# A change to a kernel

A Trainium2 kernel in raw Bass. Each change is traced through the code before it is run; then its result is given, and at the end why.

## The inputs

From the reference program:

~~~python
kernel_name = 'mk_decoder_preln_d2_seqx_r8_6e50c3'
~~~

The reference program's inputs, by name, type and shape:

~~~text
x: float32 [2, 256, 512]
ctx_4096: float32 [2, 512, 512]
L0_attn_wq: float32 [512, 512]
L0_attn_wk: float32 [512, 16]
L0_attn_wv: float32 [512, 16]
L0_attn_wo: float32 [512, 512]
L0_xattn_x1_scale: float32 [1]
L0_xattn_x1_zp: float32 [1]
L0_xattn_x2_scale: float32 [1]
L0_xattn_x2_zp: float32 [1]
L0_ffn_W_base: float32 [512, 512]
L0_ffn_b_base: float32 [512]
L0_ffn_W_router: float32 [8, 512]
L0_ffn_A: float32 [8, 16, 512]
L0_ffn_B: float32 [8, 512, 16]
L1_attn_wq: float32 [512, 512]
L1_attn_bq: float32 [512]
L1_attn_wk: float32 [512, 512]
L1_attn_bk: float32 [512]
L1_attn_wv: float32 [512, 512]
L1_attn_bv: float32 [512]
L1_attn_wl: float32 [512, 512]
L1_attn_bl: float32 [512]
L1_xattn_Wq: float32 [1536, 512]
L1_xattn_Wk: float32 [384, 512]
L1_xattn_Wv: float32 [384, 512]
L1_xattn_Wo: float32 [512, 1536]
L1_ffn_W_org: float32 [512, 512]
L1_ffn_lora_down: float32 [8, 512, 64]
L1_ffn_lora_up: float32 [8, 64, 512]
L1_ffn_lora_keys: float32 [8, 128]
L1_ffn_Wq: float32 [128, 512]
~~~

## The kernel

This version passes the check below. Parts that the changes do not touch are left out, as marked.

~~~python
from contextlib import ExitStack
import math
import concourse.bass as bass
from concourse import mybir
F32 = mybir.dt.float32
F32R = mybir.dt.float32r
BF16 = mybir.dt.bfloat16
ALU = mybir.AluOpType
ACT = mybir.ActivationFunctionType
AX = mybir.AxisListType.X
HEADS1 = "p (h t) -> p h t"
D = 512
B = 2
T = 256
P = 128
NI = T // P
C = D // P
NH, HD = 32, 16
NG = P // 4
KV, GQ, XD = 4, 4, 96
CTX = 512
SX = CTX + T
E0, R0 = 8, 16
E1, R1 = 8, 64
EPS = 1e-5
BIG = 2.0 ** 100
ROUND = 12582912.0
SX_SCALE = 1.0 / math.sqrt(XD)
ITEMS = [("wq0", 4, 512, 0), ("wkv0", 4, 32, 1), ("ctxn0", 4, 512, None), ("ctxn1", 4, 512, None), ("wo0", 4, 512, 2),
# ... lines 30 to 33 left out
ITEMS += [("wdown", 4, 512, 1), ("worg", 4, 512, 2), ("wup", 4, 512, 0)]
LOW_ON_VECTOR = ("wq0", "wk1")
ITEM = {name: k for k, (name, _, _, _) in enumerate(ITEMS)}
SCHEDULE = [("norm", 0, 0), ("turn", 0, 0), ("w", "wq0"), ("norm", 0, 1), ("w", "wkv0"), ("consts",), ("qkv0", 0), ("turn", 0, 1), ("qkv0", 1),
            ("ctxq", 0), ("w", "wo0"), ("smax0", 0), ("mrow0", 0),
            ("att0", 0, 1, 0, 8), ("mrow0", 1), ("att0", 0, 1, 8, 9), ("ctxq", 1), ("att0", 1, None, 0, 2), ("last0", 0), ("att0", 1, None, 2, 4), ("out0", 0), ("norm", 1, 0), ("att0", 1, None, 4, 5), ("turn", 1, 0),
            ("quant", 0), ("norm", 2, 0), ("att0", 1, None, 5, 7), ("turn", 2, 0), ("w", "wbase"), ("att0", 1, None, 7, 9),
            ("w", "wexp"), ("last0", 1), ("ffn0a", 0), ("out0", 1), ("w", "wexpb"), ("ffn0b", 0), ("norm", 1, 1), ("turn", 1, 1), ("quant", 1),
# ... lines 42 to 81 left out
def program(nc, dram, out, counts, schedule):
    found, total, sems = {}, {}, {}
    ctx = ExitStack()
    def semaphore(kind):
        if kind not in sems:
            sems[kind] = ctx.enter_context(nc.semaphore(kind))
        return sems[kind]
    def ev(kind, *key, by=1):
        total[kind] = total.get(kind, 0) + by
        found[(kind, *key)] = total[kind]
        return semaphore(kind), by
    def on(kind, *key):
        return semaphore(kind), counts.get((kind, *key), 1)
    def so_far(kind):
        return semaphore(kind), total[kind]
    place, banks_of = {}, {}
    def bank(pe, ring, key, *drains):
        n = banks_of.get(id(ring), 0)
        banks_of[id(ring)] = n + 1
        tile, readers = ring[n % len(ring)]
        for reader in readers:
            pe.wait_ge(*on(*reader))
        readers[:] = drains
        place[key] = tile
        return tile
    with ctx:
        def sb(name, shape, dt=F32):
            return ctx.enter_context(nc.sbuf_tensor(name, shape, dt))
        X = sb("X", [P, B * NI, D])
        H = sb("H", [P, NI, D])
        HH = sb("HH", [P, B, C, T], F32R)
        HL = sb("HL", [P, B, C, T], F32R)
        at = (nc.sbuf_base + 31) // 32 * 32
        STK = sb("STK", [P, 16384], F32R)
        ARENA = nc.alloc_sbuf_tensor_at("ARENA", [P, 16384], F32, offset=at)
        STAGE = [sb(f"stage{n}", [P, 2048]) for n in range(2)]
        WH = [sb(f"WH{n}", [P, 2048], F32R) for n in range(3)]
        WL = [sb(f"WL{n}", [P, 2048], F32R) for n in range(3)]
        PTS = sb("PTS", [P, 3072])
        PT = [PTS[:, n * 1536:(n + 1) * 1536] for n in range(2)]
        VX = sb("VX", [P, 5184])
        SG = sb("SG", [P, 2048], F32R)
        ON = sb("ON", [P, 1024])
        KS0 = sb("KS0", [P, B, T], F32R)
        KL0 = sb("KL0", [HD, B, T], F32R)
        V0 = sb("V0", [P, B, NI, 3 * HD])
        ONE0 = sb("ONE0", [P, 3 * HD])
        MT = sb("MT", [NH, T], F32R)
        MX = sb("MX", [P, B, NI, NH])
        NMX = sb("NMX", [P, B, 4, NI * 8])
# ... lines 132 to 139 left out
        var = sb("var", [P, NI])
        rstd = sb("rstd", [P, NI])
        minushalf = sb("minushalf", [P, NI])
        sc = sb("sc", [P, 16])
# ... lines 144 to 147 left out
        keys_t = sb("keys_t", [P, E1])
        wqx = sb("wqx", [P, C, P])
        ringA = [(ctx.enter_context(nc.psum_tensor(f"psA{n}", [P, 512], F32)), []) for n in range(5)]
        ringB = [(ctx.enter_context(nc.psum_tensor(f"psB{n}", [P, 512], F32)), []) for n in range(3)]
        ring1 = ringA[0:4]
        rings1 = [[ringB[0]], [ringB[1]], [ringB[2]], [ringA[4]]]
        def q2n(b):
            return VX[:, b * 1024:(b + 1) * 1024].bitcast(BF16).rearrange("p (c n) -> p c n", c=C)
        def corr(b):
            return VX[:, 2048 + b * 512:2560 + b * 512]
        bias0 = VX[:, 3072:3584]
        def q1t(b):
            return VX[:, 3584 + b * 512:4096 + b * 512].bitcast(BF16).rearrange("p (c t) -> p c t", c=C)
# ... lines 161 to 163 left out
        def hv(b, s):
            o = b * 2048 + s * 1024
            return STK[:, o:o + 1024].rearrange("p (c t) -> p c t", c=C)
        def nat1(n):
            return ARENA[:, 4096 + n * 1024:5120 + n * 1024]
        def tok1(b, n, i):
            o = 6144 + b * 4096 + n * 2048 + i * 1024
            return ARENA[:, o:o + 1024]
        def vnat1(i):
            return PTS[:, 2048 + i * 512:2560 + i * 512]
        def probs1(r):
            return PTS[:, r * 512:(r + 1) * 512]
        def turned1(r):
            return ARENA[:, 14336 + r * 512:14848 + r * 512]
        def val1(b, i):
            o = 2328 + (2 * b + i) * 544
            return VX[:, o:o + 544]
        def heads1(ap):
            return ap.rearrange(HEADS1, t=32)
        def vx(b):
            return VX[:, b * 2328:(b + 1) * 2328].rearrange("p (s k d) -> p s k d", s=6, k=KV)
        def qs0(b):
            return STK[:, b * 8192:(b + 1) * 8192].rearrange("p (h t) -> p h t", h=NH)
        def kx(b, half):
            o = b * 6144 + half * 3072
            return STK[:, o:o + 3072].rearrange("p (k s) -> p k s", k=KV)
        LAG4 = 2
        def slot4(st):
            return PT[st // 3][:, st % 3 * 512:(st % 3 + 1) * 512].rearrange("p (h q) -> p h q", h=2)
        def qx(n, half):
            o = 12288 + (n % 2) * 2048 + half * 1024
            return STK[:, o:o + 1024].rearrange("p (h t) -> p h t", h=GQ)
        sg4 = SG[:, :].rearrange("p (s m t) -> p s m t", s=2, m=C)
        sg3 = SG[:, 0:1536].rearrange("p (s c t) -> p s c t", s=2, c=3)
        sgh = SG[:, 0:512].rearrange("p (s t) -> p s t", s=2)
        expand = ON[0:1, 0:D]
        ROWS0 = 4 * HD + 1
        def half0(t, g):
            o = HD if g % 2 == 0 else 0
            return t[..., o:o + 2 * HD]
        def item(name):
            _, r, c, slot = ITEMS[ITEM[name]]
            return tuple(w[slot][:, 0:r * c].rearrange("p (r c) -> p r c", r=r) for w in (WH, WL))
        def plain(ap):
            return ap.bitcast(F32)
        last_use = {"wq0": ("p_v0", 1), "wkv0": ("p_v0", 1), "wo0": ("p_y", "out0", 1, 1), "wbase": ("p_y", "ffn0", 1, 1),
# ... lines 210 to 215 left out
        scratch0 = nc.dram_tensor("scratch0", (B, 2, D, T), F32, kind="Internal").ap()
# ... lines 217 to 220 left out
        def _(pe):
            def split_mm(o, sh, sl, mh, ml, first, last):
                pe.matmul(o, sh, mh, start=first, stop=False)
                pe.matmul(o, sh, ml, start=False, stop=False)
                return pe.matmul(o, sl, mh, start=False, stop=last)
            def scores0(pe, b, n):
                if n == 0:
                    pe.wait_ge(*on("consts"))
                    pe.wait_ge(*on("d_zero0"))
                    pe.wait_ge(*on(f"d_q0_{b}"))
                    pe.wait_ge(*on(f"d_k0_{b}"))
                i, g = (0, n) if n < 8 else (1, n - 8)
                per = 4 // (i + 1)
                t = bank(pe, ringA, ("s0", b, n), ("m0", b, n))
                tv = t[:, :].rearrange("p (h k) -> p h k", h=per)
                pe.matmul(tv[:, :, i * P:(i + 1) * P], identb[:, :], mask_s[:, :].unsqueeze(1).broadcast_to([P, per, P]),
                          start=True, stop=False, skip_group_check=True)
                for j in range(per):
                    last = pe.matmul(tv[:, j, :], qs0(b)[0:ROWS0, g * per + j, i * P:(i + 1) * P], KS0[0:ROWS0, b, 0:(i + 1) * P],
                                     start=False, stop=True, skip_group_check=True)
                last.then_inc(*ev("p_s0", b, n))
            def scores4(pe, kv, b, n):
                i, h, j = n // 8, n // 2 % 4, n % 2
                if n == 0:
                    pe.wait_ge(*on("q4_low", kv, b, 1))
                    pe.wait_ge(*on("kx_low", "kvlat", b, 2))
                    if kv == KV - 1:
                        pe.wait_ge(*on("d_kxp", "kvlat", 1))
                if n == 6:
                    pe.wait_ge(*on("d_q4p", kv, b))
                t = bank(pe, ringA, ("s4", kv, b, n), ("m4", kv, b, n))
                pe.matmul(t[:, 0:384], qx(2 * kv + b, 0)[0:XD, h, i * P:(i + 1) * P], kx(b, 0)[0:XD, kv, j * 384:(j + 1) * 384],
                          start=True, stop=True).then_inc(*ev("p_s4", kv, b, n))
# ... lines 254 to 269 left out
            for step in schedule:
# ... lines 271 to 282 left out
                            for c in range(C):
                                last = pe.transpose(t[:, c * P:(c + 1) * P], H[:, i, c * P:(c + 1) * P], ident[:, :])
                        last.then_inc(*ev("p_hT", s, b, i))
                elif what == "qkv0":
                    b, = k
                    pe.wait_ge(*on("h_low", 0, b, NI - 1))
                    wh, wl = (pe.wait_ge(*on("split_v", "wq0")), item("wq0"))[1]
                    for mp in range(2):
                        t = bank(pe, ringA, ("q0", b, mp), ("q0_low", b, mp))
                        for j in range(2):
                            m = 2 * mp + j
                            for c in range(C):
                                last = split_mm(t[:, j * T:(j + 1) * T], wh[:, c, m * P:(m + 1) * P], wl[:, c, m * P:(m + 1) * P],
                                                HH[:, b, c, :], HL[:, b, c, :], c == 0, c == C - 1)
                        last.then_inc(*ev("p_q0", b, mp))
                    pe.wait_ge(*on("split", "wkv0"))
                    wh, wl = item("wkv0")
                    t = bank(pe, ringA, ("k0", b), ("k0_low", b))
# ... lines 301 to 307 left out
                                            wh[:, c, HD:2 * HD], wl[:, c, HD:2 * HD], c == 0, c == C - 1)
                    last.then_inc(*ev("p_v0", b))
                elif what == "smax0":
                    b, = k
                    for n in range(24):
                        scores0(pe, b, n)
                elif what == "mrow0":
                    b, = k
# ... lines 316 to 319 left out
                    last.then_inc(*ev("p_mr0", b))
                elif what == "att0":
                    b, other, g0, g1 = k
                    pe.wait_ge(*on(f"d_m0_{b}"))
                    pe.wait_ge(*on("v0_out", b))
                    for g in range(g0, g1):
                        if g < NH // 4:
                            if other is not None:
                                for n in range(3 * g, 3 * g + 3):
                                    scores0(pe, other, n)
                            for j in range(2):
                                t = bank(pe, ringA, ("t0", b, g, j), ("e0", b, g, j))
                                tv = t[:, :].rearrange("p (h q) -> p h q", h=2)
                                pe.matmul(tv[:, :, 0:P], identb[:, :], mask_t[:, :].unsqueeze(1).broadcast_to([P, 2, P]),
# ... lines 334 to 500 left out
                    def values4(s):
                        hp, st = divmod(s, 6)
                        pt = slot4(st)
                        pe.wait_ge(*on("e4", kv, b, s))
                        for i in range(NI):
                            for j in range(2):
                                h = 2 * hp + j
                                last = pe.matmul(place[("o4", kv, b, i)][:, h * (XD + 1):(h + 1) * (XD + 1)], pt[:, j, i * P:(i + 1) * P], vx(b)[:, st, kv, :],
                                                 start=s == 0 and j == 0, stop=st == 5, skip_group_check=True)
                        last.then_inc(*ev("p_o4", kv, b, s))
# ... lines 511 to 589 left out
        def _(act):
            def high0(act, b, c):
                act.wait_ge(*on("p_v0", b))
                act.wait_ge(*on("normed0", b, c))
                act.activation(HH[:, b, c, :], on0, ACT.Copy).then_inc(*ev("ot0_high", b, c))
            for step in schedule:
                what, *k = step
                if what == "w":
# ... lines 598 to 601 left out
                    if before:
                        act.wait_ge(*on(*last_use[ITEMS[before[-1]][0]]))
                    act.wait_ge(*on(f"d_stage{n % 2}", name))
                    act.activation(WH[slot][:, 0:r * c], STAGE[n % 2][:, 0:r * c], ACT.Copy).then_inc(*ev("split_high", name))
                elif what == "turn":
                    s, b = k
                    for i in range(NI):
                        act.wait_ge(*on("p_hT", s, b, i))
                        t = place[("hT", s, b, i)]
                        if s == 1:
                            act.activation(q1t(b)[:, :, i * P:(i + 1) * P], t[:, 0:256].bitcast(BF16).rearrange("p (c t) -> p c t", c=C),
                                           ACT.Copy).then_inc(*ev("q1T", b, i))
                        else:
                            act.activation(HH[:, b, :, i * P:(i + 1) * P], t[:, :].rearrange("p (c t) -> p c t", c=C),
                                           ACT.Copy).then_inc(*ev("h_high", s, b, i))
                elif what == "qkv0":
                    b, = k
                    if b:
                        act.wait_ge(*on("d_w0_0"))
                    for mp in range(2):
                        act.wait_ge(*on("p_q0", b, mp))
                        act.activation(sg4[:, 0, 2 * mp:2 * mp + 2, :], place[("q0", b, mp)][:, :].rearrange("p (m t) -> p m t", m=2),
                                       ACT.Copy).then_inc(*ev("q0_high", b, mp))
                    act.wait_ge(*on("p_k0", b))
                    act.wait_ge(*on("consts_v"))
                    act.activation(KS0[0:HD, b, :], place[("k0", b)][0:HD, 0:T], ACT.Copy).then_inc(*ev("k0_high", b))
                elif what == "mrow0":
                    b, = k
                    act.wait_ge(*on("p_mr0", b))
                    if b:
                        act.wait_ge(*on("d_m0_0"))
                    act.activation(MT[:, :], place[("mr0", b)][0:NH, 0:T], ACT.Copy, scale=-1.0).then_inc(*ev("mrow0", b))
                elif what == "att0":
                    b, other, g0, g1 = k
# ... lines 636 to 732 left out
        def _(dve):
            def link(ins):
                ins.then_inc(*ev("v_step"))
                dve.wait_ge(semaphore("v_step"), total["v_step"])
            def maxima0(dve, b, n):
                i, g = (0, n) if n < 8 else (1, n - 8)
                per = 4 // (i + 1)
                dve.wait_ge(*on("p_s0", b, n))
                dve.tensor_reduce(MX[:, b, i, g * per:(g + 1) * per], place[("s0", b, n)][:, :].rearrange("p (h k) -> p h k", h=per),
                                  AX, ALU.max).then_inc(*ev("m0", b, n))
            def normed0(dve, b, c):
                dve.wait_ge(*on("p_o0", b, 2 * c + 1))
                if b or c:
                    dve.wait_ge(*so_far("normed0"))
                    dve.wait_ge(*so_far("ot0_low"))
                t = place[("o0", b, c)]
                link(dve.reciprocal(rsum0, t[:, T:2 * T]))
                dve.tensor_tensor(out=on0, in0=t[:, 0:T], in1=rsum0, op=ALU.mult).then_inc(*ev("normed0", b, c))
            def low0(dve, b, c):
                dve.wait_ge(*on("ot0_high", b, c))
                low(HL[:, b, c, :], on0, HH[:, b, c, :], ("ot0_low", b, c))
            def maxima4(dve, kv, b, n0, n1):
                if n0 == 0 and (kv or b):
                    dve.wait_ge(*on("p_mr4", *UNITS4[2 * kv + b - 1]))
                for n in range(n0, n1):
                    dve.wait_ge(*on("p_s4", kv, b, n))
                    dve.tensor_reduce(small[:, n:n + 1], place[("s4", kv, b, n)][:, 0:384], AX, ALU.max).then_inc(*ev("m4", kv, b, n))
                if n1 == 16:
                    dve.wait_ge(*on("m4", kv, b, 15))
                    dve.tensor_reduce(small[:, 16:24], small[:, 0:16].rearrange("p (g j) -> p g j", j=2), AX, ALU.max).then_inc(*ev("m4s", kv, b))
            def low(o, t, high, key):
                dve.tensor_tensor(out=o, in0=t, in1=plain(high), op=ALU.subtract).then_inc(*ev(*key))
# ... lines 765 to 767 left out
            dve.memset(ONE0[:, 0:HD], 0.0)
            dve.memset(ONE0[:, HD:2 * HD], 1.0)
            dve.memset(ONE0[:, 2 * HD:3 * HD], 0.0)
            dve.memset(plain(MT[:, :]), 0.0)
            dve.memset(onesb[:, :], 1.0)
            dve.memset(plain(KS0[:, :, :]), 1.0).then_inc(*ev("consts_v"))
            dve.wait_ge(*on("d_sc"))
            link(dve.reciprocal(sc[:, 4:5], sc[:, 0:1]))
            link(dve.reciprocal(sc[:, 5:6], sc[:, 2:3]))
            link(dve.tensor_scalar(sc[:, 6:7], sc[:, 1:2], -128.0, None, ALU.add))
            link(dve.tensor_scalar(sc[:, 7:8], sc[:, 3:4], -128.0, None, ALU.add))
            link(dve.tensor_tensor(out=sc[:, 8:9], in0=sc[:, 0:1], in1=sc[:, 2:3], op=ALU.mult))
            link(dve.tensor_scalar(sc[:, 9:10], sc[:, 6:7], sc[:, 8:9], -1.0, ALU.mult, ALU.mult))
            link(dve.tensor_scalar(sc[:, 10:11], sc[:, 9:10], sc[:, 7:8], -float(CTX), ALU.mult, ALU.mult))
            link(dve.tensor_scalar(sc[:, 11:12], sc[:, 7:8], -1.0, None, ALU.mult))
            for step in schedule:
                what, *k = step
                if what == "w" and k[0] in LOW_ON_VECTOR:
                    name, = k
                    n = ITEM[name]
                    _, r, c, slot = ITEMS[n]
                    dve.wait_ge(*on("split_high", name))
                    dve.tensor_tensor(out=WL[slot][:, 0:r * c], in0=STAGE[n % 2][:, 0:r * c], in1=plain(WH[slot][:, 0:r * c]),
                                      op=ALU.subtract).then_inc(*ev("split_v", name))
                elif what == "norm":
                    s, b = k
                    if s == 0:
                        dve.wait_ge(*on(f"d_x{b}"))
                    for i in range(NI):
                        last = dve.bn_stats(stats[:, i, :], X[:, 2 * b + i, :])
                    link(last)
                    if s or b:
                        dve.wait_ge(*so_far("h"))
# ... lines 801 to 803 left out
                    dve.tensor_scalar(var[:, :], mv[:, :, 1], EPS, None, ALU.add).then_inc(*ev("var", s, b))
# ... lines 805 to 821 left out
                elif what == "turn":
                    s, b = k
                    if s != 1:
# ... lines 825 to 832 left out
                        if s == 5:
                            link(dve.tensor_tensor(out=small[:, 32:36], in0=small[:, 24:28], in1=small[:, 28:32], op=ALU.add))
                            dve.tensor_scalar(small[:, 32:36], small[:, 32:36], 1.0 / T, None, ALU.mult).then_inc(*ev("mean", b))
                elif what == "qkv0":
                    b, = k
                    for mp in range(2):
                        dve.wait_ge(*on("p_q0", b, mp))
                        dve.wait_ge(*on("q0_high", b, mp))
                        low(sg4[:, 1, 2 * mp:2 * mp + 2, :], place[("q0", b, mp)][:, :].rearrange("p (m t) -> p m t", m=2),
                            sg4[:, 0, 2 * mp:2 * mp + 2, :], ("q0_low", b, mp))
                    dve.wait_ge(*on("k0_high", b))
                    low(KL0[:, b, :], place[("k0", b)][0:HD, 0:T], KS0[0:HD, b, :], ("k0_low", b))
                    dve.wait_ge(*on("p_v0", b))
                    dve.tensor_copy(V0[:, b, :, HD:2 * HD], place[("v0", b)][:, 0:2 * HD].rearrange("p (i d) -> p i d", i=NI)).then_inc(*ev("v0_out", b))
                elif what == "smax0":
                    b, = k
                    for n in range(24):
                        maxima0(dve, b, n)
                elif what == "att0":
                    b, other, g0, g1 = k
# ... lines 853 to 877 left out
                    dve.tensor_scalar(q2n(b).rearrange("p c n -> p (c n)"), st[:, :], ROUND, ROUND + 128.0, ALU.add, ALU.subtract).then_inc(*ev("q2", b))
# ... lines 879 to 963 left out
                    def top(r):
                        dve.wait_ge(*on("p_s1", b, 2 * half + 1))
                        dve.tensor_reduce(NMX[:, b, r, :], place[("s1", b, r)][:, :].rearrange("p (g k) -> p g k", k=32),
                                          AX, ALU.max, negate=True).then_inc(*ev("top1", b, r))
                    def sub(r):
                        dve.wait_ge(*on("top1", b, r))
                        if b:
                            dve.wait_ge(*on("turned1", 0, r))
                        dve.tensor_tensor(out=probs1(r).rearrange("p (g k) -> p g k", k=32), in0=place[("s1", b, r)][:, :].rearrange("p (g k) -> p g k", k=32),
                                          in1=NMX[:, b, r, :].unsqueeze(2).broadcast_to([P, NI * 8, 32]), op=ALU.add).then_inc(*ev("sub1", b, r))
                    def turned(r):
                        dve.wait_ge(*on("e1", b, r))
                        if b:
                            dve.wait_ge(*on("p_o1", 0, 3))
                        dve.transpose(turned1(r), probs1(r)).then_inc(*ev("turned1", b, r))
# ... lines 979 to 1078 left out
        def _(pool):
            def load(n):
                if n >= len(ITEMS):
                    return
                name, r, c, _ = ITEMS[n]
                if n >= 2:
                    before, _, _, slot = ITEMS[n - 2]
                    pool.wait_ge(*(on("q2", int(before[-1])) if slot is None else on("split_v" if before in LOW_ON_VECTOR else "split", before)))
                pool.dma_start(STAGE[n % 2][:, 0:r * c].rearrange("p (r c) -> p r c", r=r),
                               dram[name].rearrange("(r p) c -> p r c", p=P)).then_inc(*ev(f"d_stage{n % 2}", name, by=16))
            load(0)
            load(1)
# ... lines 1091 to 1094 left out
            pool.memset(minushalf[:, :], -0.5).then_inc(*ev("minushalf"))
            pool.wait_ge(*on("minushalf"))
            loaded = 2
            for step in schedule:
                what, *k = step
                if what == "consts":
                    pool.memset(identb[:, :], 0.0)
                    pool.memset(mask_s[:, :], 0.0)
                    pool.memset(mask_t[:, :], 0.0)
# ... lines 1104 to 1107 left out
                    pool.affine_select(out=mask_t[:, :], in_=mask_t[:, :], compare_op=ALU.is_ge, fill=-BIG, base=0, pattern=[[1, P]], channel_multiplier=-1)
                    pool.affine_select(out=tri[:, :, :], in_=tri[:, :, :], compare_op=ALU.is_gt, fill=0.0, base=0,
                                       pattern=[[1, E0], [-1, E0]], channel_multiplier=0).then_inc(*ev("consts"))
                elif what == "w":
                    name, = k
                    n = ITEM[name]
                    _, r, c, slot = ITEMS[n]
# ... lines 1115 to 1144 left out
                elif what == "p1" and k[1] == 2:
                    b, _, i = k
                    pool.wait_ge(*on("d_bias1"))
                    pool.wait_ge(*on("vflat1", b, i))
                    pool.tensor_tensor(out=vnat1(i), in0=vnat1(i), in1=bias1v, op=ALU.add).then_inc(*ev("vnat1", b, i))
                elif what == "norm":
                    s, b = k
                    pool.wait_ge(*on("var", s, b))
                    pool.tensor_tensor(out=rstd[:, :], in0=var[:, :], in1=minushalf[:, :], op=ALU.pow).then_inc(*ev("rstd", s, b))
        @block.sync
        def _(sp):
            sp.dma_start(X[:, 0:2, :], dram["x"][0:T, :].rearrange("(i p) d -> p i d", p=P)).then_inc(*ev("d_x0", by=16))
            sp.dma_start(sc[:, 0:4], dram["scales"].partition_broadcast(P)).then_inc(*ev("d_sc", by=16))
            sp.dma_start(X[:, 2:4, :], dram["x"][T:2 * T, :].rearrange("(i p) d -> p i d", p=P)).then_inc(*ev("d_x1", by=16))
            sp.dma_start(bias0, dram["bias0"].partition_broadcast(P)).then_inc(*ev("d_bias0", by=16))
            sp.dma_start(keys_t[:, :], dram["keys"]).then_inc(*ev("d_mix", by=16))
            sp.dma_start(wqx[:, :, :], dram["wqx"].rearrange("(c p) k -> p c k", p=P)).then_inc(*ev("d_mix", by=16))
            sp.wait_ge(*on("consts_v"))
            sp.dma_start(plain(STK[4 * HD:ROWS0, :]).rearrange("p (n t) -> p n t", t=T), plain(MT[0:1, :]).unsqueeze(1).broadcast_to([1, B * NH, T])
                         ).then_inc(*ev("d_zero0", by=16))
            for step in schedule:
                what, *k = step
                if what == "qkv0":
                    b, = k
                    sp.wait_ge(*on("q0_high", b, 1))
                    sp.wait_ge(*on("q0_low", b, 1))
                    sp.dma_start(scratch0[b].rearrange("s (m p) t -> p s m t", p=P), plain(SG[:, :]).rearrange("p (s m t) -> p s m t", s=2, m=C)
                                 ).then_inc(*ev(f"d_w0_{b}", by=16))
                    sp.wait_ge(*on("k0_low", b))
                    sp.dma_start(plain(KS0[HD:2 * HD, b, :]), plain(KS0[0:HD, b, :])).then_inc(*ev(f"d_k0_{b}", by=16))
                    for row in (2, 3):
                        sp.dma_start(plain(KS0[row * HD:(row + 1) * HD, b, :]), plain(KL0[:, b, :])).then_inc(*ev(f"d_k0_{b}", by=16))
                    sp.wait_ge(*on(f"d_w0_{b}"))
                    for row, half in enumerate((0, 1, 0, 1)):
                        sp.dma_start(plain(qs0(b)[row * HD:(row + 1) * HD, :, :]), scratch0[b, half].rearrange("(h d) t -> d h t", d=HD)
                                     ).then_inc(*ev(f"d_q0_{b}", by=16))
                elif what == "mrow0":
                    b, = k
                    sp.wait_ge(*on("mrow0", b))
                    sp.dma_start(plain(qs0(b)[4 * HD:ROWS0, :, :]), plain(MT[:, :])).then_inc(*ev(f"d_m0_{b}", by=16))
                elif what == "quant" and k[0] == 1:
                    sp.wait_ge(*on("p_y", "quant", 1, 1))
                    sp.wait_ge(*on("corr", 1))
                    sp.dma_start(VX[:, 0:3 * D], dram["biases1"].partition_broadcast(P)).then_inc(*ev("d_bias1", by=16))
                elif what == "kk":
                    of, b, m = k
# ... lines 1191 to 1218 left out
def kernel(**inputs):
    import numpy as np
    def packed(w):
        heads = w.reshape(D, 4, XD)
        return np.concatenate([np.concatenate([heads[:, m], heads[:, 3, 32 * m:32 * m + 32]], axis=1) for m in range(3)], axis=1)
# ... lines 1224 to 1244 left out
    def build(counts):
        nc = bacc.Bacc("TRN2", target_bir_lowering=False, num_devices=1, dynamic_dma_scratch_size=8192)
        dram = {k: nc.dram_tensor(f"in_{k}", arrays[f"in_{k}"].shape, mybir.dt.from_np(arrays[f"in_{k}"].dtype), kind="ExternalInput").ap() for k in t}
        out = nc.dram_tensor("out_0", (B * T, D), F32, kind="ExternalOutput").ap()
        return nc, program(nc, dram, out, counts, SCHEDULE)
    _, counts = build({})
    nc, _ = build(counts)
# ... lines 1252 to 1254 left out
~~~

## The check

Each version is built for the chip and then run in the instruction-level simulator with its race detector on. The run must end, and the outputs must be finite and agree with the reference within bounds. A version can fail by a data race, a semaphore race, a deadlock, NaN or inf, wrong values, a read of memory that it has not written, or a refusal by the build. The simulator fills memory that was never written with NaN and refuses most reads of bytes that still belong to an earlier tile. The race detector takes semaphore waits and drains, with what follows from them, as order. Queue order serves between TensorE's matmuls and transposes, except in the row-tile case below; on another engine it does not order a compute instruction's write after an earlier compute instruction's read, whatever the distance. It also counts as data races, when nothing orders them, two engines on one PSUM bank and 32-partition quadrant, reads included; two matmuls from different row tiles of one tiling mode into one bank and quadrant; and two Pool instructions in which different Q7 cores both read or both write the same 16 partitions, the cores being counted from each operand's start partition. A wait on an engine's compute instruction covers its earlier compute instructions. Most reads of SBUF or PSUM bytes last written under another tensor's name are refused, padding included.

## Change 1, to the kernel above

~~~diff
--- before.py
+++ after.py
@@ -34,8 +34,9 @@
 ITEMS += [("wdown", 4, 512, 1), ("worg", 4, 512, 2), ("wup", 4, 512, 0)]
 LOW_ON_VECTOR = ("wq0", "wk1")
 ITEM = {name: k for k, (name, _, _, _) in enumerate(ITEMS)}
-SCHEDULE = [("norm", 0, 0), ("turn", 0, 0), ("w", "wq0"), ("norm", 0, 1), ("w", "wkv0"), ("consts",), ("qkv0", 0), ("turn", 0, 1), ("qkv0", 1),
-            ("ctxq", 0), ("w", "wo0"), ("smax0", 0), ("mrow0", 0),
+SCHEDULE = [("norm", 0, 0), ("w", "wq0"), ("turn", 0, 0), ("norm", 0, 1), ("w", "wkv0"), ("consts",),
+            ("q0", 0, 0), ("q0", 0, 1), ("kv0", 0), ("turn", 0, 1), ("q0", 1, 0), ("ctxq", 0), ("smax0", 0, 0, 4), ("q0", 1, 1), ("smax0", 0, 8, 16),
+            ("kv0", 1), ("smax0", 0, 4, 8), ("w", "wo0"), ("smax0", 0, 16, 24), ("mrow0", 0),
             ("att0", 0, 1, 0, 8), ("mrow0", 1), ("att0", 0, 1, 8, 9), ("ctxq", 1), ("att0", 1, None, 0, 2), ("last0", 0), ("att0", 1, None, 2, 4), ("out0", 0), ("norm", 1, 0), ("att0", 1, None, 4, 5), ("turn", 1, 0),
             ("quant", 0), ("norm", 2, 0), ("att0", 1, None, 5, 7), ("turn", 2, 0), ("w", "wbase"), ("att0", 1, None, 7, 9),
             ("w", "wexp"), ("last0", 1), ("ffn0a", 0), ("out0", 1), ("w", "wexpb"), ("ffn0b", 0), ("norm", 1, 1), ("turn", 1, 1), ("quant", 1),
@@ -197,7 +198,9 @@
         sg3 = SG[:, 0:1536].rearrange("p (s c t) -> p s c t", s=2, c=3)
         sgh = SG[:, 0:512].rearrange("p (s t) -> p s t", s=2)
         expand = ON[0:1, 0:D]
-        ROWS0 = 4 * HD + 1
+        ROWS0 = 6 * HD
+        TOP0 = 2 * HD
+        SETS0 = ((0, 0), (HD, 1), (4 * HD, 0), (5 * HD, 1))
         def half0(t, g):
             o = HD if g % 2 == 0 else 0
             return t[..., o:o + 2 * HD]
@@ -226,9 +229,11 @@
             def scores0(pe, b, n):
                 if n == 0:
                     pe.wait_ge(*on("consts"))
-                    pe.wait_ge(*on("d_zero0"))
-                    pe.wait_ge(*on(f"d_q0_{b}"))
+                    pe.wait_ge(*on("zero0", b))
                     pe.wait_ge(*on(f"d_k0_{b}"))
+                if n in (0, 4):
+                    pe.wait_ge(*on(f"d_q0_{b}_{n // 4}"))
+                    pe.wait_ge(*on(f"d_qa0_{b}_{n // 4}"))
                 i, g = (0, n) if n < 8 else (1, n - 8)
                 per = 4 // (i + 1)
                 t = bank(pe, ringA, ("s0", b, n), ("m0", b, n))
@@ -283,18 +288,22 @@
                             for c in range(C):
                                 last = pe.transpose(t[:, c * P:(c + 1) * P], H[:, i, c * P:(c + 1) * P], ident[:, :])
                         last.then_inc(*ev("p_hT", s, b, i))
-                elif what == "qkv0":
-                    b, = k
-                    pe.wait_ge(*on("h_low", 0, b, NI - 1))
-                    wh, wl = (pe.wait_ge(*on("split_v", "wq0")), item("wq0"))[1]
-                    for mp in range(2):
-                        t = bank(pe, ringA, ("q0", b, mp), ("q0_low", b, mp))
-                        for j in range(2):
-                            m = 2 * mp + j
-                            for c in range(C):
-                                last = split_mm(t[:, j * T:(j + 1) * T], wh[:, c, m * P:(m + 1) * P], wl[:, c, m * P:(m + 1) * P],
-                                                HH[:, b, c, :], HL[:, b, c, :], c == 0, c == C - 1)
-                        last.then_inc(*ev("p_q0", b, mp))
+                elif what == "q0":
+                    b, mp = k
+                    if mp == 0:
+                        pe.wait_ge(*on("h_low", 0, b, NI - 1))
+                    wh, wl = item("wq0")
+                    t = bank(pe, ringA, ("q0", b, mp), ("q0_low", b, mp))
+                    for j in range(2):
+                        m = 2 * mp + j
+                        for c in range(C):
+                            if b == 0 and m == 0:
+                                pe.wait_ge(*on("split_v", "wq0", c))
+                            last = split_mm(t[:, j * T:(j + 1) * T], wh[:, c, m * P:(m + 1) * P], wl[:, c, m * P:(m + 1) * P],
+                                            HH[:, b, c, :], HL[:, b, c, :], c == 0, c == C - 1)
+                    last.then_inc(*ev("p_q0", b, mp))
+                elif what == "kv0":
+                    b, = k
                     pe.wait_ge(*on("split", "wkv0"))
                     wh, wl = item("wkv0")
                     t = bank(pe, ringA, ("k0", b), ("k0_low", b))
@@ -308,8 +317,8 @@
                                             wh[:, c, HD:2 * HD], wl[:, c, HD:2 * HD], c == 0, c == C - 1)
                     last.then_inc(*ev("p_v0", b))
                 elif what == "smax0":
-                    b, = k
-                    for n in range(24):
+                    b, n0, n1 = k
+                    for n in range(n0, n1):
                         scores0(pe, b, n)
                 elif what == "mrow0":
                     b, = k
@@ -320,13 +329,14 @@
                     last.then_inc(*ev("p_mr0", b))
                 elif what == "att0":
                     b, other, g0, g1 = k
-                    pe.wait_ge(*on(f"d_m0_{b}"))
-                    pe.wait_ge(*on("v0_out", b))
                     for g in range(g0, g1):
                         if g < NH // 4:
                             if other is not None:
                                 for n in range(3 * g, 3 * g + 3):
                                     scores0(pe, other, n)
+                            if g == 0:
+                                pe.wait_ge(*on(f"d_m0_{b}"))
+                                pe.wait_ge(*on("v0_out", b))
                             for j in range(2):
                                 t = bank(pe, ringA, ("t0", b, g, j), ("e0", b, g, j))
                                 tv = t[:, :].rearrange("p (h q) -> p h q", h=2)
@@ -602,6 +612,10 @@
                     if before:
                         act.wait_ge(*on(*last_use[ITEMS[before[-1]][0]]))
                     act.wait_ge(*on(f"d_stage{n % 2}", name))
+                    if name == "wq0":
+                        for j in range(r):
+                            act.activation(WH[slot][:, j * c:(j + 1) * c], STAGE[n % 2][:, j * c:(j + 1) * c], ACT.Copy).then_inc(*ev("split_high", name, j))
+                        continue
                     act.activation(WH[slot][:, 0:r * c], STAGE[n % 2][:, 0:r * c], ACT.Copy).then_inc(*ev("split_high", name))
                 elif what == "turn":
                     s, b = k
@@ -614,17 +628,24 @@
                         else:
                             act.activation(HH[:, b, :, i * P:(i + 1) * P], t[:, :].rearrange("p (c t) -> p c t", c=C),
                                            ACT.Copy).then_inc(*ev("h_high", s, b, i))
-                elif what == "qkv0":
-                    b, = k
+                elif what == "q0":
+                    b, mp = k
+                    act.wait_ge(*on("p_q0", b, mp))
                     if b:
-                        act.wait_ge(*on("d_w0_0"))
-                    for mp in range(2):
-                        act.wait_ge(*on("p_q0", b, mp))
-                        act.activation(sg4[:, 0, 2 * mp:2 * mp + 2, :], place[("q0", b, mp)][:, :].rearrange("p (m t) -> p m t", m=2),
-                                       ACT.Copy).then_inc(*ev("q0_high", b, mp))
+                        act.wait_ge(*on(f"d_w0_0_{mp}"))
+                    act.activation(sg4[:, 0, 2 * mp:2 * mp + 2, :], place[("q0", b, mp)][:, :].rearrange("p (m t) -> p m t", m=2),
+                                   ACT.Copy).then_inc(*ev("q0_high", b, mp))
+                elif what == "kv0":
+                    b, = k
                     act.wait_ge(*on("p_k0", b))
                     act.wait_ge(*on("consts_v"))
                     act.activation(KS0[0:HD, b, :], place[("k0", b)][0:HD, 0:T], ACT.Copy).then_inc(*ev("k0_high", b))
+                    for mp in range(2):
+                        act.wait_ge(*on(f"d_w0_{b}_{mp}"))
+                        for row, half in SETS0[2:4]:
+                            act.dma_start(plain(qs0(b)[row:row + HD, 16 * mp:16 * mp + 16, :]),
+                                          scratch0[b, half, 2 * mp * P:2 * (mp + 1) * P].rearrange("(h d) t -> d h t", d=HD)
+                                          ).then_inc(*ev(f"d_qa0_{b}_{mp}", by=16))
                 elif what == "mrow0":
                     b, = k
                     act.wait_ge(*on("p_mr0", b))
@@ -768,21 +789,30 @@
             dve.memset(ONE0[:, 0:HD], 0.0)
             dve.memset(ONE0[:, HD:2 * HD], 1.0)
             dve.memset(ONE0[:, 2 * HD:3 * HD], 0.0)
-            dve.memset(plain(MT[:, :]), 0.0)
             dve.memset(onesb[:, :], 1.0)
-            dve.memset(plain(KS0[:, :, :]), 1.0).then_inc(*ev("consts_v"))
-            dve.wait_ge(*on("d_sc"))
-            link(dve.reciprocal(sc[:, 4:5], sc[:, 0:1]))
-            link(dve.reciprocal(sc[:, 5:6], sc[:, 2:3]))
-            link(dve.tensor_scalar(sc[:, 6:7], sc[:, 1:2], -128.0, None, ALU.add))
-            link(dve.tensor_scalar(sc[:, 7:8], sc[:, 3:4], -128.0, None, ALU.add))
-            link(dve.tensor_tensor(out=sc[:, 8:9], in0=sc[:, 0:1], in1=sc[:, 2:3], op=ALU.mult))
-            link(dve.tensor_scalar(sc[:, 9:10], sc[:, 6:7], sc[:, 8:9], -1.0, ALU.mult, ALU.mult))
-            link(dve.tensor_scalar(sc[:, 10:11], sc[:, 9:10], sc[:, 7:8], -float(CTX), ALU.mult, ALU.mult))
-            link(dve.tensor_scalar(sc[:, 11:12], sc[:, 7:8], -1.0, None, ALU.mult))
+            link(dve.memset(plain(KS0[:, :, :]), 0.0))
+            dve.memset(plain(KS0[TOP0:TOP0 + 1, :, :]), 1.0).then_inc(*ev("consts_v"))
             for step in schedule:
                 what, *k = step
-                if what == "w" and k[0] in LOW_ON_VECTOR:
+                if what == "consts":
+                    dve.wait_ge(*on("d_sc"))
+                    link(dve.reciprocal(sc[:, 4:5], sc[:, 0:1]))
+                    link(dve.reciprocal(sc[:, 5:6], sc[:, 2:3]))
+                    link(dve.tensor_scalar(sc[:, 6:7], sc[:, 1:2], -128.0, None, ALU.add))
+                    link(dve.tensor_scalar(sc[:, 7:8], sc[:, 3:4], -128.0, None, ALU.add))
+                    link(dve.tensor_tensor(out=sc[:, 8:9], in0=sc[:, 0:1], in1=sc[:, 2:3], op=ALU.mult))
+                    link(dve.tensor_scalar(sc[:, 9:10], sc[:, 6:7], sc[:, 8:9], -1.0, ALU.mult, ALU.mult))
+                    link(dve.tensor_scalar(sc[:, 10:11], sc[:, 9:10], sc[:, 7:8], -float(CTX), ALU.mult, ALU.mult))
+                    link(dve.tensor_scalar(sc[:, 11:12], sc[:, 7:8], -1.0, None, ALU.mult))
+                elif what == "w" and k == ["wq0"]:
+                    n = ITEM["wq0"]
+                    _, r, c, slot = ITEMS[n]
+                    for j in range(r):
+                        dve.wait_ge(*on("split_high", "wq0", j))
+                        own = slice(j * c, (j + 1) * c)
+                        dve.tensor_tensor(out=WL[slot][:, own], in0=STAGE[n % 2][:, own], in1=plain(WH[slot][:, own]),
+                                          op=ALU.subtract).then_inc(*ev("split_v", "wq0", j))
+                elif what == "w" and k[0] in LOW_ON_VECTOR:
                     name, = k
                     n = ITEM[name]
                     _, r, c, slot = ITEMS[n]
@@ -791,9 +821,11 @@
                                       op=ALU.subtract).then_inc(*ev("split_v", name))
                 elif what == "norm":
                     s, b = k
-                    if s == 0:
-                        dve.wait_ge(*on(f"d_x{b}"))
-                    for i in range(NI):
+                    if s == 0 and b:
+                        dve.wait_ge(*on("d_x1"))
+                    for i in range(NI):
+                        if s == 0 and b == 0:
+                            dve.wait_ge(*on("d_x0", NI - 1))
                         last = dve.bn_stats(stats[:, i, :], X[:, 2 * b + i, :])
                     link(last)
                     if s or b:
@@ -833,20 +865,20 @@
                         if s == 5:
                             link(dve.tensor_tensor(out=small[:, 32:36], in0=small[:, 24:28], in1=small[:, 28:32], op=ALU.add))
                             dve.tensor_scalar(small[:, 32:36], small[:, 32:36], 1.0 / T, None, ALU.mult).then_inc(*ev("mean", b))
-                elif what == "qkv0":
-                    b, = k
-                    for mp in range(2):
-                        dve.wait_ge(*on("p_q0", b, mp))
-                        dve.wait_ge(*on("q0_high", b, mp))
-                        low(sg4[:, 1, 2 * mp:2 * mp + 2, :], place[("q0", b, mp)][:, :].rearrange("p (m t) -> p m t", m=2),
-                            sg4[:, 0, 2 * mp:2 * mp + 2, :], ("q0_low", b, mp))
+                elif what == "q0":
+                    b, mp = k
+                    dve.wait_ge(*on("q0_high", b, mp))
+                    low(sg4[:, 1, 2 * mp:2 * mp + 2, :], place[("q0", b, mp)][:, :].rearrange("p (m t) -> p m t", m=2),
+                        sg4[:, 0, 2 * mp:2 * mp + 2, :], ("q0_low", b, mp))
+                elif what == "kv0":
+                    b, = k
                     dve.wait_ge(*on("k0_high", b))
                     low(KL0[:, b, :], place[("k0", b)][0:HD, 0:T], KS0[0:HD, b, :], ("k0_low", b))
                     dve.wait_ge(*on("p_v0", b))
                     dve.tensor_copy(V0[:, b, :, HD:2 * HD], place[("v0", b)][:, 0:2 * HD].rearrange("p (i d) -> p i d", i=NI)).then_inc(*ev("v0_out", b))
                 elif what == "smax0":
-                    b, = k
-                    for n in range(24):
+                    b, n0, n1 = k
+                    for n in range(n0, n1):
                         maxima0(dve, b, n)
                 elif what == "att0":
                     b, other, g0, g1 = k
@@ -1083,7 +1115,8 @@
                 name, r, c, _ = ITEMS[n]
                 if n >= 2:
                     before, _, _, slot = ITEMS[n - 2]
-                    pool.wait_ge(*(on("q2", int(before[-1])) if slot is None else on("split_v" if before in LOW_ON_VECTOR else "split", before)))
+                    pool.wait_ge(*(on("q2", int(before[-1])) if slot is None else on("split_v", "wq0", C - 1) if before == "wq0" else
+                                   on("split_v" if before in LOW_ON_VECTOR else "split", before)))
                 pool.dma_start(STAGE[n % 2][:, 0:r * c].rearrange("p (r c) -> p r c", r=r),
                                dram[name].rearrange("(r p) c -> p r c", p=P)).then_inc(*ev(f"d_stage{n % 2}", name, by=16))
             load(0)
@@ -1095,6 +1128,10 @@
             pool.memset(minushalf[:, :], -0.5).then_inc(*ev("minushalf"))
             pool.wait_ge(*on("minushalf"))
             loaded = 2
+            def zeros0(b):
+                pool.wait_ge(*(on("consts") if b else on("rstd", 0, 0)))
+                pool.memset(plain(STK[TOP0:2 * TOP0, b * 8192:(b + 1) * 8192]), 0.0).then_inc(*ev("zero0", b))
+                pool.wait_ge(*on("zero0", b))
             for step in schedule:
                 what, *k = step
                 if what == "consts":
@@ -1108,6 +1145,7 @@
                     pool.affine_select(out=mask_t[:, :], in_=mask_t[:, :], compare_op=ALU.is_ge, fill=-BIG, base=0, pattern=[[1, P]], channel_multiplier=-1)
                     pool.affine_select(out=tri[:, :, :], in_=tri[:, :, :], compare_op=ALU.is_gt, fill=0.0, base=0,
                                        pattern=[[1, E0], [-1, E0]], channel_multiplier=0).then_inc(*ev("consts"))
+                    zeros0(1)
                 elif what == "w":
                     name, = k
                     n = ITEM[name]
@@ -1151,37 +1189,42 @@
                     s, b = k
                     pool.wait_ge(*on("var", s, b))
                     pool.tensor_tensor(out=rstd[:, :], in0=var[:, :], in1=minushalf[:, :], op=ALU.pow).then_inc(*ev("rstd", s, b))
+                    if s == 0 and b == 0:
+                        zeros0(0)
         @block.sync
         def _(sp):
-            sp.dma_start(X[:, 0:2, :], dram["x"][0:T, :].rearrange("(i p) d -> p i d", p=P)).then_inc(*ev("d_x0", by=16))
+            for i in range(NI):
+                sp.dma_start(X[:, i, :], dram["x"][i * P:(i + 1) * P, :]).then_inc(*ev("d_x0", i, by=16))
             sp.dma_start(sc[:, 0:4], dram["scales"].partition_broadcast(P)).then_inc(*ev("d_sc", by=16))
             sp.dma_start(X[:, 2:4, :], dram["x"][T:2 * T, :].rearrange("(i p) d -> p i d", p=P)).then_inc(*ev("d_x1", by=16))
-            sp.dma_start(bias0, dram["bias0"].partition_broadcast(P)).then_inc(*ev("d_bias0", by=16))
-            sp.dma_start(keys_t[:, :], dram["keys"]).then_inc(*ev("d_mix", by=16))
-            sp.dma_start(wqx[:, :, :], dram["wqx"].rearrange("(c p) k -> p c k", p=P)).then_inc(*ev("d_mix", by=16))
-            sp.wait_ge(*on("consts_v"))
-            sp.dma_start(plain(STK[4 * HD:ROWS0, :]).rearrange("p (n t) -> p n t", t=T), plain(MT[0:1, :]).unsqueeze(1).broadcast_to([1, B * NH, T])
-                         ).then_inc(*ev("d_zero0", by=16))
             for step in schedule:
                 what, *k = step
-                if what == "qkv0":
-                    b, = k
-                    sp.wait_ge(*on("q0_high", b, 1))
-                    sp.wait_ge(*on("q0_low", b, 1))
-                    sp.dma_start(scratch0[b].rearrange("s (m p) t -> p s m t", p=P), plain(SG[:, :]).rearrange("p (s m t) -> p s m t", s=2, m=C)
-                                 ).then_inc(*ev(f"d_w0_{b}", by=16))
+                if what == "q0":
+                    b, mp = k
+                    for half, made in enumerate(("q0_high", "q0_low")):
+                        sp.wait_ge(*on(made, b, mp))
+                        sp.dma_start(scratch0[b, half, 2 * mp * P:2 * (mp + 1) * P].rearrange("(m p) t -> p m t", p=P), plain(sg4[:, half, 2 * mp:2 * mp + 2, :])
+                                     ).then_inc(*ev(f"d_w0_{b}_{mp}", by=16))
+                elif what == "kv0":
+                    b, = k
                     sp.wait_ge(*on("k0_low", b))
                     sp.dma_start(plain(KS0[HD:2 * HD, b, :]), plain(KS0[0:HD, b, :])).then_inc(*ev(f"d_k0_{b}", by=16))
-                    for row in (2, 3):
-                        sp.dma_start(plain(KS0[row * HD:(row + 1) * HD, b, :]), plain(KL0[:, b, :])).then_inc(*ev(f"d_k0_{b}", by=16))
-                    sp.wait_ge(*on(f"d_w0_{b}"))
-                    for row, half in enumerate((0, 1, 0, 1)):
-                        sp.dma_start(plain(qs0(b)[row * HD:(row + 1) * HD, :, :]), scratch0[b, half].rearrange("(h d) t -> d h t", d=HD)
-                                     ).then_inc(*ev(f"d_q0_{b}", by=16))
+                    for row, _ in SETS0[2:4]:
+                        sp.dma_start(plain(KS0[row:row + HD, b, :]), plain(KL0[:, b, :])).then_inc(*ev(f"d_k0_{b}", by=16))
+                    for mp in range(2):
+                        sp.wait_ge(*on(f"d_w0_{b}_{mp}"))
+                        for row, half in SETS0[0:2]:
+                            sp.dma_start(plain(qs0(b)[row:row + HD, 16 * mp:16 * mp + 16, :]),
+                                         scratch0[b, half, 2 * mp * P:2 * (mp + 1) * P].rearrange("(h d) t -> d h t", d=HD)
+                                         ).then_inc(*ev(f"d_q0_{b}_{mp}", by=16))
+                    if b == 0:
+                        sp.dma_start(bias0, dram["bias0"].partition_broadcast(P)).then_inc(*ev("d_bias0", by=16))
+                        sp.dma_start(keys_t[:, :], dram["keys"]).then_inc(*ev("d_mix", by=16))
+                        sp.dma_start(wqx[:, :, :], dram["wqx"].rearrange("(c p) k -> p c k", p=P)).then_inc(*ev("d_mix", by=16))
                 elif what == "mrow0":
                     b, = k
                     sp.wait_ge(*on("mrow0", b))
-                    sp.dma_start(plain(qs0(b)[4 * HD:ROWS0, :, :]), plain(MT[:, :])).then_inc(*ev(f"d_m0_{b}", by=16))
+                    sp.dma_start(plain(qs0(b)[TOP0:TOP0 + 1, :, :]), plain(MT[:, :])).then_inc(*ev(f"d_m0_{b}", by=16))
                 elif what == "quant" and k[0] == 1:
                     sp.wait_ge(*on("p_y", "quant", 1, 1))
                     sp.wait_ge(*on("corr", 1))
~~~

### Trace

1. Hunks in order.
- SCHEDULE: "qkv0" becomes "q0" (b, mp) and "kv0" (b), smax0 takes ranges, and wq0 and wo0 move.
- ROWS0 goes from 65 to 96, with TOP0=32 and SETS0 rows 0, 16, 64, 80.
- scores0: waits on zero0, d_k0, d_q0_b_mp and d_qa0_b_mp.
- PE: q0 and kv0 split; split_v taken per chunk c; the d_m0 and v0_out waits move to g==0 behind scores0(other).
- ACT: wq0 high in four pieces; q0; kv0 with new DMAs into STK rows 64..95.
- DVE: MT memset dropped; KS0 zeros, then row 32 ones; the sc chain moves to "consts"; wq0 low in four; d_x0 wait; q0/kv0/smax0.
- Pool: the load wait names split_v wq0 3; memsets of STK[32:64] raise zero0.
- SP: batch 0 of X in two DMAs, four scratch writes per b, half-size qs0 reads, later bias0/keys/wqx, d_m0 to row 32.

2. Does the contraction still give the product? K rows: 0..15 and 16..31 hold kh, by ACT and by `KS0[HD:2 * HD]`. Rows 64..79 and 80..95 hold KL0. Q rows 0, 16, 64, 80 hold high, low, high, low. That yields all four products. Row 32 has K=1 and Q=0, later the negated max. Rows 33..63 have K=0 and Q=0. The sum equals the old one.

3. Is any of the 96 rows unwritten at the first read? KS0 is fully zeroed and row 32 set to one. For Q, SP fills 0..31, ACT fills 64..95 and Pool fills 32..63. At n==0 PE waits `on("zero0", b)`; at n 0 and 4 it waits for both DMA semaphores. All 96 rows are covered.

4. Do the half waits match the heads? n=0..3 has per=4, heads 0..15, mp=0. Schedule range 8..16 gives i=1, g=0..7, per=2, heads 0..15, again mp=0. Range 4..8 waits for mp=1 at n=4, and 16..24 is g=8..15, heads 16..31, after it. In att0, scores for the other b run 0..23 in order, so n=4 precedes every head of 16 or more. The DMA fills `16 * mp:16 * mp + 16` from scratch rows 256mp..256mp+255, which is 16 heads of 16.

5. Semaphore values. d_w0_b_mp gets two DMAs from SP, 32 in all; `found` keeps the last, so ACT and SP wait for 32. d_q0 and d_qa0 are also 32 each, each fed by one issuer. d_x0 is raised by two DMAs, keys 0 and 1. Could a wait at 16 be met by either? DVE asks only for `on("d_x0", NI - 1)`, which is 32. The Trainium skill's DMA page warns that an intermediate value says nothing about which bytes landed; none is used. d_k0 keeps three DMAs on a cumulative 48, the last value. zero0 counts 1 and 2, both from Pool. m0 and p_s0 rise in the new order 0..3, 8..15, 4..7, 16..23 on both engines; for b=0 the last is still 23.

6. Is SG overwritten while a scratch DMA reads it? ACT for b=1 waits `on(f"d_w0_0_{mp}")` at 32, which covers both halves, before writing the high part. DVE writes the low part after q0_high(1, mp), so it inherits that wait. The dropped p_q0 wait on DVE follows from q0_high as well, and that also keeps ACT and DVE apart on the bank.

7. KS0 writes. The zero memset is linked before row 32 is set; consts_v sits on the second memset. ACT waits for consts_v before KS0[0:16]. SP waits for k0_low, which DVE issues behind k0_high, so its copies come after both the memsets and ACT's write. Starts at partition 32 are quadrant starts.

8. Pool core mapping: the STK memset starts at 32, so cores 0 and 1 serve partitions that cores 2 and 3 serve in full-height instructions. The GPSIMD page of the Trainium skill says consecutive Pool instructions are no barrier between cores. zeros0(0) waits for rstd(0,0) before and zero0 after. zeros0(1) waits for consts, set on the final affine_select, and then for zero0. Both neighbours are fenced.

9. Is row 32 written by d_m0 while it is read or zeroed? SP waits for mrow0(b), from ACT after p_mr0, and PE issued that behind its zero0 wait. So the memset precedes the DMA. The smax reads precede it on the PE queue, whose completion p_mr0 stands for. The MT memset existed for the removed zero DMA; the activation writes all of `MT[:, :]`, shape [32, 256], before its own DMA.

10. Weights. Chunk j is 512 columns of stage 0; DVE waits for split_high j and PE for split_v c at m==0, b==0. Later m need no more, as c=3 has passed. load(2) waits for split_v 3, which implies ACT's reads are over too. ACT's `continue` leaves only that step. last_use wq0 is p_v0 1, and kv0 1 follows q0(1,1) on PE, so slot 0 and HH keep their protection.

11. Deadlock walk. ACT at kv0(0) raises k0_high first, then waits for d_w0_0_0 and d_w0_0_1. SP issued those in its q0 steps, needing q0_low(0,1), which DVE gives before kv0. SP kv0(0) needs k0_low, which needs only k0_high. PE turn(0,1) is not behind ACT's kv0(0). DVE smax0(0..3) needs p_s0, which needs d_q0_0_0 and d_qa0_0_0, both issued at kv0(0), before SP's and ACT's q0 steps of b=1. PE q0(1,1) takes a bank whose old reader is an earlier m0 or drain in DVE's own order. At kv0(1), d_w0_1_mp needs q0_low(1,1), which DVE issues before smax0(8..15). No cycle appears.

12. att0 waits: with g0=0 the first group meets `if g == 0`, for b=0 and b=1 alike; later calls follow on the same queue. scores0(1, 0..2) ahead of them use their own operands and free banks. This is sound.

13. Moved DMAs and the sc chain. bias0 goes out on SP after kv0(0), before ctxq 0, and nothing it waits for needs ctxq. sc is computed at "consts", ahead of ctxq, each result linked. The ctxq readers, other users of SG, and any leftover wait on the old names d_w0_1 or d_x0 are in left-out lines.

14. New operands: `act.dma_start` moves DRAM to SBUF from an HWDGE engine, fp32 to fp32 views, with no cast. scratch0[b, half, rows] is [256, 256], and both rearrangements match in shape. The destination's partition comes from dim 0. This is legal.

15. Weighing. No printed line yields a fault. The riskiest new access is PE's read of STK rows 32..95, fed by Pool and ACT; `pe.wait_ge(*on("zero0", b))` and the d_qa0 wait close it. The residue is left-out code holding an old name. The forecast is a pass.

Verdict before the run: it passes the check (chance of passing: 83 in 100).

### Result

The version passed the check. It also gave the right result on a Trainium2 chip.

## Why change 1 passed

A near version failed with a data race:

~~~text
RaceCondition: Serialization hazard (Pool instruction with Q7 core 0 writing SBUF partitions 32-47 then Pool instruction with Q7 core 2 writing SBUF partitions 32-47): the earlier instruction is Pool instruction #13 and engine Pool is only synchronized with Pool instructions through #11 when the current instruction issues; two Q7 cores both reading, or both writing, the same 16 SBUF partitions at the same time can corrupt data and hang the Pool engine (seen on trn2 hardware). Make the Pool engine wait for the earlier instruction's completion before it issues the current one.
Earlier instruction:
[cut]
~~~

From that version to this one:

~~~diff
--- before.py
+++ after.py
@@ -1130,10 +1130,10 @@
             loaded = 2
             def zeros0(b):
+                pool.wait_ge(*(on("consts") if b else on("rstd", 0, 0)))
                 pool.memset(plain(STK[TOP0:2 * TOP0, b * 8192:(b + 1) * 8192]), 0.0).then_inc(*ev("zero0", b))
+                pool.wait_ge(*on("zero0", b))
             for step in schedule:
                 what, *k = step
-                if what == "turn" and k[0] == 0:
-                    zeros0(k[1])
-                elif what == "consts":
+                if what == "consts":
                     pool.memset(identb[:, :], 0.0)
                     pool.memset(mask_s[:, :], 0.0)
@@ -1146,4 +1146,5 @@
                     pool.affine_select(out=tri[:, :, :], in_=tri[:, :, :], compare_op=ALU.is_gt, fill=0.0, base=0,
                                        pattern=[[1, E0], [-1, E0]], channel_multiplier=0).then_inc(*ev("consts"))
+                    zeros0(1)
                 elif what == "w":
                     name, = k
@@ -1189,4 +1190,6 @@
                     pool.wait_ge(*on("var", s, b))
                     pool.tensor_tensor(out=rstd[:, :], in0=var[:, :], in1=minushalf[:, :], op=ALU.pow).then_inc(*ev("rstd", s, b))
+                    if s == 0 and b == 0:
+                        zeros0(0)
         @block.sync
         def _(sp):
~~~

The most fragile place is the Pool memset of `STK[TOP0:2 * TOP0, ...]`. It starts at partition 32. The message decides the rule: cores are counted from the operand's start partition, so core 0 writes 32-47 here, while a full-height Pool instruction writes 32-47 with core 2. The GPSIMD page of the Trainium skill adds that consecutive Pool instructions are no barrier between cores.

The near version called `zeros0(k[1])` at each `turn` of stage 0 and had no wait around the memset. Its message reports core 0, then core 2, writing 32-47, with Pool synchronized only through #11 while the earlier instruction is #13. The earlier one is likely the batch-0 memset, and the later one a full-height write such as the `rstd` one in `("norm", 0, 1)`; the message names neither.

Here `pool.wait_ge(*(on("consts") if b else on("rstd", 0, 0)))` drains earlier Pool work before each memset. `pool.wait_ge(*on("zero0", b))` holds later Pool work until it is done. `zeros0(0)` now follows the `rstd` instruction and `zeros0(1)` follows the final `affine_select`, so each front wait names the instruction just before it.

The new rows also reach PE in order, through `pe.wait_ge(*on("zero0", b))`, `d_q0` and `d_qa0`.

The trace in hindsight. The forecast was right. Step 8 decided it: it found the shifted core map of a memset that starts at 32 and closed it with the waits on both sides. Steps 3 and 4 closed the other real risk, the coverage of the 96 rows and the half waits. Step 13 left open the `sc` readers, other users of `SG` and old semaphore names, which are in left-out lines; the passing run settles those doubts. Its claim that nothing `bias0` waits for needs `ctxq` is borne out by the printed SP code, where only waits of the `q0` and `kv0` steps of batch 0 stand ahead of that DMA. Step 11's bank walk also depended partly on unseen drains, and the run shows no deadlock.

To carry over. When a change adds a Pool instruction whose operand starts at a partition other than 0, recount the Q7 cores from that start, and check for a completion wait or an explicit drain between it and each other Pool instruction with which different cores both read or both write the same 16 partitions.
